# A change to a kernel

A Trainium2 kernel in raw Bass. Each change is traced through the code before it is run; then its result is given, and at the end why.

## The inputs

From the reference program:

~~~python
kernel_name = 'mk_decoder_postln_d4_seqx_r4_2deed3'
~~~

The reference program's inputs, by name, type and shape:

~~~text
x: float32 [4, 1024, 256]
ctx_1024: float32 [4, 77, 256]
fside_BxS2_0: float32 [4, 77]
L0_attn_W_qkv: float32 [768, 256]
L0_attn_b_qkv: float32 [768]
L0_attn_W_proj: float32 [256, 256]
L0_attn_b_proj: float32 [256]
L0_attn_s_act_qkv: float32 []
L0_attn_zp_act_qkv: float32 []
L0_attn_s_w_qkv: float32 [768]
L0_attn_zp_w_qkv: float32 [768]
L0_attn_s_attn: float32 []
L0_attn_zp_attn: float32 []
L0_attn_s_act_proj: float32 []
L0_attn_zp_act_proj: float32 []
L0_attn_s_w_proj: float32 [256]
L0_attn_zp_w_proj: float32 [256]
L0_xattn_Wq: float32 [256, 256]
L0_xattn_Wk: float32 [256, 256]
L0_xattn_Wv: float32 [256, 256]
L0_xattn_Wo: float32 [256, 256]
L0_ffn_wg: float32 [256, 8]
L0_ffn_w_gate: float32 [8, 256, 1024]
L0_ffn_w_down: float32 [8, 1024, 256]
L1_attn_Wq: float32 [256, 256]
L1_attn_bq: float32 [256]
L1_attn_Wk: float32 [256, 256]
L1_attn_bk: float32 [256]
L1_attn_Wv: float32 [256, 256]
L1_attn_bv: float32 [256]
L1_attn_q_scale: float32 [16]
L1_attn_q_bias: float32 [16]
L1_attn_k_scale: float32 [16]
L1_attn_k_bias: float32 [16]
L1_attn_v_scale: float32 [16]
L1_attn_v_bias: float32 [16]
L1_attn_Wo: float32 [256, 256]
L1_attn_bo: float32 [256]
L1_ffn_wqkv: float32 [2, 256, 1536]
L1_ffn_q_scale: float32 [2, 64]
L1_ffn_k_scale: float32 [2, 64]
L1_ffn_wo: float32 [2, 512, 256]
L1_ffn_ln_g: float32 [2, 256]
L1_ffn_ln_b: float32 [2, 256]
L1_ffn_w1: float32 [2, 256, 1364]
L1_ffn_b1: float32 [2, 1364]
L1_ffn_w2: float32 [2, 682, 256]
L1_ffn_b2: float32 [2, 256]
L2_attn_norm_w: float32 [256]
L2_attn_in_proj_w: float32 [1024, 256]
L2_attn_conv_w: float32 [512, 1, 4]
L2_attn_conv_b: float32 [512]
L2_attn_x_proj_w: float32 [96, 512]
L2_attn_dt_proj_w: float32 [512, 64]
L2_attn_dt_proj_b: float32 [512]
L2_attn_A_log: float32 [512, 16]
L2_attn_D: float32 [512]
L2_attn_out_proj_w: float32 [256, 512]
L2_xattn_W: float32 [256, 512]
L2_xattn_b: float32 [256]
L2_ffn_W_fc: float32 [1024, 256]
L2_ffn_W_proj: float32 [256, 1024]
L3_attn_Wq: float32 [256, 256]
L3_attn_bq: float32 [256]
L3_attn_Wk: float32 [256, 64]
L3_attn_bk: float32 [64]
L3_attn_Wv: float32 [256, 64]
L3_attn_bv: float32 [64]
L3_attn_Wc: float32 [64, 64]
L3_attn_We: float32 [64, 64]
L3_attn_Wo: float32 [256, 256]
L3_attn_bo: float32 [256]
L3_attn_gamma: float32 [256]
L3_attn_beta: float32 [256]
L3_xattn_Wq: float32 [256, 256]
L3_xattn_Wkv: float32 [256, 512]
L3_xattn_Wout: float32 [256, 256]
L3_xattn_bout: float32 [256]
L3_ffn_w_queries: float32 [256, 256]
L3_ffn_keys: float32 [4, 128, 2, 32]
L3_ffn_down_embed: float32 [4096, 256]
L3_ffn_up_embed: float32 [4096, 256]
L3_ffn_w_gate: float32 [512, 256]
L3_ffn_w_up: float32 [512, 256]
L3_ffn_w_down: float32 [256, 512]
~~~

## The kernel

This version passes the check below. Parts that the changes do not touch are left out, as marked.

~~~python
from contextlib import ExitStack, contextmanager
import concourse.bass as bass
from concourse import mybir
F32 = mybir.dt.float32
BF16 = mybir.dt.bfloat16
U32 = mybir.dt.uint32
U8 = mybir.dt.uint8
ALU = mybir.AluOpType
ACT = mybir.ActivationFunctionType
AX = mybir.AxisListType
P = 128
BATCH, SEQ, DIM = 4, 1024, 256
TOKENS = BATCH * SEQ
CTX = 77
# ... lines 15 to 17 left out
HEADS, HEAD = 16, 16
SLOT = 32
PACK = P // SLOT
# ... lines 21 to 23 left out
FAR = -float(2 ** 60)
# ... lines 25 to 29 left out
C_ROWS = C_SLOTS + P
C_PARTROW = C_ROWS + 1
# ... lines 32 to 39 left out
def step(nc, names):
# ... lines 41 to 51 left out
def in_order(eng, sem):
    count = [0]
    def then(instruction):
        count[0] += 1
# ... lines 56 to 63 stand in the diff
                sp.dma_start(dst, src).then_inc(loaded, 16)
            sp.wait_ge(loaded, 16 * len(pairs))
class Chip:
    def __init__(self, nc, ctx, io):
        self.nc, self.io, self.ctx = nc, io, ctx
# ... lines 69 to 77 left out
    def c(self, start, n=P):
        return self.const[:, start:start + n]
def add_norm(chip, toks, psum, product=None, ready=None, bias=None, affine=None, keeps=1.0, beside=None, zero_mean=False):
# ... lines 81 to 169 left out
def centre_products(chip, weights, biases=()):
# ... lines 171 to 179 left out
                def _(pe):
                    for n, bias in enumerate(biases):
                        for c in range(FC):
                            last = nc.tensor.matmul(bias_ps[:, n:n + 1], chip.c(C_MEAN), bias[:, c:c + 1], start=(c == 0), stop=(c == FC - 1))
                        last.then_inc(bias_means, 1)
            @block.vector
            def _(dve):
                then = in_order(dve, dve_step)
                for n, chunk in enumerate(chunks):
                    then(nc.vector.reduce_sum(means[:, n:n + 1], chunk, AX.X))
                then(nc.vector.tensor_scalar(means[:, :], means[:, :], 1.0 / DIM, None, ALU.mult))
                for n, chunk in enumerate(chunks):
                    then(nc.vector.tensor_scalar(chunk, chunk, means[:, n:n + 1], None, ALU.subtract))
                for n, bias in enumerate(biases):
                    dve.wait_ge(bias_means, n + 1)
                    then(nc.vector.tensor_scalar(bias, bias, bias_ps[:, n:n + 1], None, ALU.subtract))
def group_slice(g):
    return bass.ds(g * GROUP, GROUP)
def fake_quant(nc, then, tmp, level, src, scalars, out):
    inv, zero, scale = (scalars[:, n:n + 1] for n in range(3))
# ... lines 200 to 202 left out
PARTS = 3
PAIRS = [(0, 0), (0, 1), (0, 2), (1, 0), (1, 1), (2, 0)]
STACK = len(PAIRS) * HEAD
HALF_HEADS = P // HEAD
HALVES = SEQ // GROUP
PER_HALF = GROUP // P
# ... lines 209 to 215 left out
def split_attention(chip, mode, params, key_bias=None, norm=None, quant=None):
    nc, io = chip.nc, chip.io
    w, wo, b_qk, v_bias, bo = params
    quantised, normed, causal, cross = (mode == m for m in ("quant", "normed", "causal", "cross"))
    own, context, maxed = not cross, cross or causal, not quantised
    extra = PARTS if cross or quantised else 0
    max_row = STACK + extra
    rows = max_row + (PARTS if maxed else 0)
    scale = quant[:, 3:4] if quantised else HEAD ** -0.5
    sides = 2 if own else 1
# ... lines 226 to 296 left out
        for place, step_ in staggered(1, 1, 0) + (staggered(3 * (HGS // 2 * per_group) + 1, 0, 1) if has_next else []):
# ... lines 298 to 325 left out
        order = []
# ... lines 327 to 336 left out
        order, due, turned = [], {}, []
# ... lines 338 to 380 left out
    with ExitStack() as ctx:
        sb = lambda name, shape, dt=F32: ctx.enter_context(sbuf(nc, name, shape, dt))
        q_stack = sb("query_stack", [rows, HEADS, SEQ], BF16)
        ot = sb("heads_out", [P, 2, GROUP])
        joined = sb("joined_heads", [P, FC, SEQ])
        out_sq = sb("out_squares", [P, HALVES, FC, GROUP]) if own else None
        probs = sb("probs", [P, 2, 2, 2, GROUP])
        parts = sb("parts", [P, PARTS, SEQ], BF16)
# ... lines 389 to 393 left out
        inverse = sb("inverse", [P, raws, PER_HALF * PACK])
# ... lines 395 to 399 left out
        scratch = [nc.dram_tensor(f"{mode}_parts_{t}", (PARTS, DIM, SEQ), BF16).ap() for t in range(2)]
        if own:
            k_stack = sb("key_stack", [rows, HEADS, SEQ], BF16)
            v = sb("head_values", [P, TILES, HEADS, SLOT])
        if maxed:
            row_max = sb("row_max", [P, PACK, TILES, kinds])
# ... lines 406 to 408 left out
            top_dram = nc.dram_tensor(f"{mode}_top", (PARTS, PACK, SEQ), BF16).ap()
        if context:
            keys_c = sb("context_keys", [rows, HEADS, BATCH * CTX], BF16) if cross else None
            context_parts = nc.dram_tensor(f"{mode}_context_parts", (PARTS, DIM, BATCH * CTX), BF16).ap()
            keys_now = sb("context_keys_now", [rows, HEADS, CTX], BF16)
            values_c = sb("context_values", [CTX, BATCH, HEADS, HEAD])
            values_now = sb("context_values_now", [CTX, HEADS, SLOT])
# ... lines 416 to 451 stand in the diff
            place = {}
            for step_ in order:
                place[step_] = sum(1 for other in place if other[0] == step_[0])
            ring = {step_: r for r, step_ in enumerate(s for s in order if s[0] in ring_kinds)}
# ... lines 456 to 458 left out
            quick = b is None or cross
            raw_index = lambda step_: HALVES * step_[1] + step_[2]
            heads_of = lambda m: slice(m * HALF_HEADS, (m + 1) * HALF_HEADS)
            old_slots = HGS // 2 * per_group
# ... lines 463 to 473 stand in the diff
                k_of = lambda step_: prepared.index((step_[1], step_[2]))
                last_read = [max(r for s, r in ring.items() if s[0] in ("project", "vproj") and (s[1], s[2]) == which) for which in prepared]
                def split(eng, ops, then, step_):
                    _, m, nx, t = step_
                    count = sides * k_of(step_) + t
                    if normed:
# ... lines 480 to 482 left out
                    if count:
                        eng.wait_ge(written, 16 * PARTS * count)
# ... lines 485 to 488 left out
                    ops.tensor_tensor(parts[:, 2, :], own_f, parts[:, 1, :], ALU.subtract).then_inc(parts_ready, 1)
# ... lines 490 to 493 left out
                def _(pe):
# ... lines 495 to 508 left out
                    for step_ in order:
# ... lines 510 to 567 left out
                        elif kind == "scores":
# ... lines 569 to 577 left out
                            for i in range(2):
                                h = PACK * g + 2 * pair + i
                                k_rows = CTX if kt is None else P
                                keys = keys_now[0:rows, h, :] if kt is None else k_stack[0:rows, h, kt * P:(kt + 1) * P]
# ... lines 582 to 654 left out
                def _(act):
                    for step_ in order:
# ... lines 657 to 692 left out
                        elif kind == "scores":
# ... lines 694 to 700 left out
                            if quantised:
                                act.wait_ge(scores_read, e + 1)
                                nc.scalar.activation(dst, levels[:, e % 2, :, :], ACT.Exp, bias=quant[:, 4:5], scale=scale).then_inc(probs_ready, 1)
# ... lines 704 to 714 left out
                        elif kind == "out_squares":
                            j = step_[1]
                            act.wait_ge(ring_read, ring[("out_mean", j) if quantised else ("out", j, FC - 1)] + 1)
                            for c in range(FC):
                                nc.scalar.activation(out_sq[:, j, c, :], x_of(b_before, j, c), ACT.Square).then_inc(out_squared, 1)
                        elif kind == "out_root":
                            act.wait_ge(ring_read, ring[("out_var", HALVES - 1)] + 1)
                            nc.scalar.activation(chip.root[:, :, :], chip.root[:, :, :], ACT.Sqrt, bias=chip.eps[:, 0:1]).then_inc(out_root_ready, 1)
                        elif kind == "den_wide":
                            _, g, half = step_
                            act.wait_ge(ring_read, ring[("sums", g, half)] + 1)
                            nc.scalar.activation(wide_inverse[:, half % raws, :, :], inverse[:, half % raws, :].rearrange("p (n o) -> p n o", o=1)
                                                 .to_broadcast((P, PER_HALF * PACK, SLOT)), ACT.Copy).then_inc(wide_ready, 1)
                @block.vector
# ... lines 729 to 734 stand in the diff
                        if held in ring and kind != "normal":
                            r = ring[held]
# ... lines 737 to 739 left out
                        if kind == "stage" and quantised:
# ... lines 741 to 743 left out
                            fake_quant(nc, then, part, byte_room[:, 0:GROUP], x_of(batch_of(nx), piece // FC, piece % FC), quant[:, 8:11], part).then_inc(staged, 1)
                        elif kind == "project":
                            _, m, nx, t, j = step_
                            if k_of(step_):
                                dve.wait_ge(parts_ready, sides * k_of(step_))
                            factor = quant[:, 1:2] if quantised and t == 0 else 1.0
                            ts(features[:, t, j * GROUP:(j + 1) * GROUP], src, factor, b_qk[:, t, m:m + 1], ALU.mult, ALU.add).then_inc(ring_read, 1)
# ... lines 751 to 829 left out
                        elif kind == "out_inverse":
                            dve.wait_ge(out_root_ready, 1)
                            nc.vector.reciprocal(chip.root[:, :, :], chip.root[:, :, :]).then_inc(out_inverse_ready, 1)
# ... lines 833 to 840 left out
                        elif kind == "sums":
                            _, g, half = step_
                            nc.vector.reciprocal(inverse[:, half % raws, :], src[:, 0:PER_HALF * PACK]).then_inc(ring_read, 1)
                        elif kind == "scaled":
# ... lines 845 to 847 left out
                                dve.wait_ge(heads_joined[place[step_] % 2], 16 * PACK * (place[step_] // 2))
                            tt(out, raw_out[:, half % raws, :], src, ALU.mult).then_inc(ring_read, 1)
# ... lines 850 to 855 stand in the diff
                    tt, copy = nc.gpsimd.tensor_tensor, nc.gpsimd.tensor_copy
                    for step_ in order:
                        kind = step_[0]
                        if kind == "contexts":
# ... lines 860 to 864 left out
                            if cross:
                                copy(keys_now[:, own_heads, :], keys_c[:, own_heads, bass.ds(batch_of(nx) * CTX, CTX)]).then_inc(now_ready, 1)
                            copy(values_now[:, own_heads, 0:HEAD], values_c[:, bass.ds(batch_of(nx), 1), own_heads, :].rearrange("p o h d -> p (o h) d")).then_inc(now_ready, 1)
                        elif kind == "split" and not quick:
                            split(pool, nc.gpsimd, then, step_)
                        elif kind == "vaffine":
                            _, m, nx = step_
                            pool.wait_ge(v_scaled, k_of(step_) + 1)
                            every = v[:, :, heads_of(m), 0:HEAD]
# ... lines 874 to 879 stand in the diff
                        kind = step_[0]
                        if kind == "contexts" and not cross:
# ... lines 882 to 884 left out
                            for n, pair in enumerate(PAIRS):
                                source = context_parts[pair[1], m * P:(m + 1) * P, bass.ds(batch_of(nx) * CTX, CTX)]
                                sp.dma_start(keys_now[n * HEAD:(n + 1) * HEAD, heads_of(m), :], source.rearrange("(h r) t -> r h t", r=HEAD)).then_inc(keys_loaded, 16)
                        elif kind == ("split" if cross else "stack"):
# ... lines 889 to 892 left out
                            sp.wait_ge(parts_ready, count + 1)
                            stack_parts(nc, sp, scratch[t], parts[:, :, :], k_stack if t else q_stack, SEQ, t, m, written, stacked[m], 16 * PARTS * count)
                        elif kind == "turn":
# ... lines 896 to 899 left out
                            sp.dma_start(q_stack[max_row:rows, PACK * g:PACK * (g + 1), :], top_dram).then_inc(top_loaded, 16)
# ... lines 901 to 912 left out
                    for m, nx in prepared:
                        sp.wait_ge(stacked[m], 16 * len(PAIRS) * sides)
# ... lines 915 to 923 left out
        def batch(order, b, b_next, b_before=None, closes=True):
# ... lines 925 to 927 left out
            if b is not None and closes:
                with banks(nc, "norm_psum", [P, 8, GROUP], F32) as norm_ps:
                    add_norm(chip, [bass.ds(b * SEQ + j * GROUP, GROUP) for j in range(HALVES)], norm_ps,
                             product=(wo, lambda j, k: joined[:, k, j * GROUP:(j + 1) * GROUP]), bias=bo, zero_mean=not quantised)
        batch(first_order, None, 0)
        if cross:
            with nc.Fori(0, BATCH - 1) as b:
                batch(main_order(True), b, b + 1)
            batch(main_order(False), BATCH - 1, None)
        else:
            batch(own_order(True, False), 0, 1, closes=False)
# ... lines 939 to 952 stand in the diff
                for c in range(FC):
                    last = nc.tensor.matmul(ps[:, m, 0:width], w[:, 1, c, m * P:(m + 1) * P], chip.ctx_t[:, c, :], start=(c == 0), stop=(c == FC - 1))
                last.then_inc(projected, 1)
            for b in range(BATCH):
                for c in range(FC):
                    last = nc.tensor.matmul(ps[0:CTX, 2 + b, 0:DIM], chip.ctx_t[:, c, b * CTX:(b + 1) * CTX], w[:, 2, c, :], start=(c == 0), stop=(c == FC - 1))
                last.then_inc(projected, 1)
        @block.scalar
        def _(act):
            for m in range(FC):
                act.wait_ge(projected, m + 1)
                nc.scalar.activation(f[:, m, 0:width], ps[:, m, 0:width], ACT.Copy).then_inc(features_ready, 1)
            for b in range(BATCH):
                act.wait_ge(projected, FC + b + 1)
                nc.scalar.activation(values_c[:, b, :, :], ps[0:CTX, 2 + b, 0:DIM].rearrange("p (h d) -> p h d", d=HEAD), ACT.Copy).then_inc(values_ready, 1)
            act.wait_ge(values_ready, BATCH)
        @block.vector
        def _(dve):
# ... lines 971 to 976 left out
            for n, (src, dst, ready) in enumerate(jobs):
                m = n - len(jobs) + FC
                if m >= 0:
                    dve.wait_ge(features_ready, m + 1)
# ... lines 981 to 987 left out
        def _(sp):
            if key_bias is not None:
                sp.wait_ge(bias_parts, 1)
                at = nc.dram_tensor(f"{mode}_bias_parts", (PARTS, width), BF16).ap()
                sp.dma_start(at.rearrange("(o p) t -> o p t", o=1), parts[0:1, :, bias_at:bias_at + width]).then_inc(bias_written, 16)
                sp.wait_ge(bias_written, 16)
                for h in range(HEADS):
                    sp.dma_start(keys_c[STACK:STACK + PARTS, h, :], at).then_inc(stacked, 16)
            for m in range(FC):
                sp.wait_ge(parts_ready, m + 1)
                own_parts = parts[:, :, m * width:(m + 1) * width]
                if keys_c is not None:
                    stack_parts(nc, sp, scratch, own_parts, keys_c, width, 1, m, written, stacked, 16 * PARTS * m)
                else:
                    for p in range(PARTS):
                        sp.dma_start(scratch[p, m * P:(m + 1) * P, :], own_parts[:, p, :]).then_inc(written, 16)
# ... lines 1004 to 1010 stand in the diff
    wo = sb("split_wo", [P, FC, DIM])
    b_qk = sb("split_b", [P, 2, FC])
    bo = sb("split_bo", [P, FC])
    vb = sb("split_vb", [P, DIM]) if v_bias else None
# ... lines 1015 to 1021 stand in the diff
    with ExitStack() as ctx:
        sb = lambda name, shape: ctx.enter_context(sbuf(nc, name, shape, F32))
        params = load_split(chip, ctx, "L0_attn")
        w, wo, b_qk, _, _ = params
        ten = sb("scalars", [P, 8])
        quant = sb("quant", [P, 11])
        quant_x = quant[:, 8:11]
# ... lines 1029 to 1066 left out
        split_attention(chip, "quant", params, quant=quant)
def cross_attention(chip):
    nc, io = chip.nc, chip.io
    groups, per = BATCH * HGS, GROUP // P
    halves_of_heads = BATCH * FC
    ahead = 3
    max_row = STACK + PARTS
# ... lines 1074 to 1086 stand in the diff
        parts = sb("parts", [P, 2, PARTS, SEQ], BF16)
        raw_out = sb("raw_out", [P, 2, GROUP])
        inverse = sb("inverse", [P, 2, per * PACK])
        wide_inverse = sb("wide_inverse", [P, 2, per * PACK, SLOT])
# ... lines 1091 to 1093 left out
        features = chip.z[:, :, :, :].rearrange("p n c t -> p n (c t)")
        out_sq, root = chip.sq, chip.root
# ... lines 1096 to 1113 stand in the diff
        queries = lambda g, i: g // 2 % ahead * HALF_HEADS + g % 2 * PACK + i
        with banks(nc, "scores", [P, 4, GROUP], F32) as s_ps, banks(nc, "ring", [P, 3, GROUP], F32) as r_ps, banks(nc, "outputs", [P, GROUP], F32) as o_ps, step(
                nc, "parts_ready written stacked ring_ready ring_read top_ready top_written top_loaded scores_ready probs_ready outputs_added raw_ready "
                    "wide_ready joined_0 joined_1 out_squared out_root_ready out_inverse_ready dve_step pool_step") as (
                block, parts_ready, written, stacked, ring_ready, ring_read, top_ready, top_written, top_loaded, scores_ready, probs_ready, outputs_added, raw_ready,
                wide_ready, joined_0, joined_1, out_squared, out_root_ready, out_inverse_ready, dve_step, pool_step):
# ... lines 1120 to 1359 left out
def cross_order(groups, halves_of_heads, per):
# ... lines 1361 to 1392 left out
    order = []
    for n in range(min(n for n, _ in plan), max(n for n, _ in plan) + 1):
# ... lines 1395 to 1399 left out
        order += [("values", n - 1)] if 0 < n <= slots else []
        order += plan.get((n, 2), [])
    return order
def normed_attention(chip):
# ... lines 1404 to 1415 stand in the diff
                nc.tensor.matmul(mean_ps[:, :], chip.c(C_HEADMEAN), b_qk[:, :, :].rearrange("p t m -> p (t m)"),
                                 start=True, stop=True).then_inc(means_ready, 1)
            @block.vector
            def _(dve):
                then = in_order(dve, dve_step)
                heads = [w[:, :, :, :].rearrange("p t c (h d) -> p (t c h) d", d=HEAD), v_bias[:, :].rearrange("p (h d) -> p h d", d=HEAD)]
# ... lines 1422 to 1434 left out
def causal_attention(chip):
    with ExitStack() as ctx:
        params = load_split(chip, ctx, "L3_xattn", v_bias=False)
        centre_products(chip, [params[1]], [params[4]])
        split_attention(chip, "causal", params)
KV_HEADS = 4
REPEAT = HEADS // KV_HEADS
def linear_attention(chip):
    nc, io = chip.nc, chip.io
    with ExitStack() as ctx:
        sb = lambda name, shape: ctx.enter_context(sbuf(nc, name, shape, F32))
# ... lines 1446 to 1448 left out
        wo, bo = sb("linear_wo", [P, REPEAT, DIM]), sb("linear_bo", [P, FC])
# ... lines 1450 to 1459 left out
            def _(dve):
                nc.vector.tensor_scalar(bq[:, 1, :], bq[:, 0, :], 1.0, None, ALU.add).then_inc(set_, 1)
                nc.vector.memset(k_rows[:, :, :, :, :], 0.0).then_inc(set_, 1)
                nc.vector.memset(v_rows[:, :, :, :, HEAD + 1:], 0.0).then_inc(set_, 1)
                nc.vector.memset(v_rows[:, :, :, :, HEAD:HEAD + 1], 1.0).then_inc(set_, 1)
                dve.wait_ge(set_, 4)
# ... lines 1466 to 1469 left out
def linear_order():
# ... lines 1471 to 1475 left out
        at = slot * TILES * (m - 1)
# ... lines 1477 to 1500 left out
    order, chunks = [], TILES * BATCH
    for n in range(min(plan) // slot, max(plan) // slot + 1):
        live = lambda k, step_: [step_] if 0 <= k < chunks else []
        extra = [plan.get(slot * n + p, []) for p in range(slot)]
# ... lines 1505 to 1510 left out
def linear_stretch(chip, w, q_f, k_f, k_rows, v_rows, ot):
# ... lines 1512 to 1514 left out
    own = lambda g: slice(SLOT * g, SLOT * g + HEAD)
    per = PER_HALF
    order = linear_order()
# ... lines 1518 to 1521 left out
    with ExitStack() as ctx:
        sb = lambda name, shape: ctx.enter_context(sbuf(nc, name, shape, F32))
# ... lines 1524 to 1527 left out
        inverse, wide = sb("linear_inverse", [P, 2, KV_HEADS * REPEAT]), sb("linear_inverse_wide", [P, 2, KV_HEADS * REPEAT, SLOT])
# ... lines 1529 to 1658 left out
                            last = nc.tensor.matmul(out, w["wo"][:, r, c * P:(c + 1) * P], ot[:, r, part(j)], start=(r == 0), stop=(r == REPEAT - 1))
# ... lines 1660 to 1817 left out
    nc, io = chip.nc, chip.io
    with ExitStack() as ctx:
        rows = ctx.enter_context(sbuf(nc, "context_rows", [CTX, BATCH, DIM], F32))
# ... lines 1821 to 1831 left out
                def _(dve):
                    nc.vector.tensor_copy(stage[:, :, :], chip.ctx_t[:, :, bass.ds(b * CTX, CTX)]).then_inc(staged, 1)
                    nc.vector.tensor_copy(stage_rows[:, 0, :], rows[:, bass.ds(b, 1), :].rearrange("p o d -> p (o d)")).then_inc(staged, 1)
                    dve.wait_ge(staged, 2)
                @block.tensor
                def _(pe):
                    pe.wait_ge(staged, 2)
                    for j in range(halves):
                        for c in range(FC):
                            last = nc.tensor.matmul(ps[0:CTX, j, :], stage[:, c, :], chip.xt[:, c, tok(j)], start=(c == 0), stop=(c == FC - 1))
                        last.then_inc(products_ready, 1)
                @block.scalar
                def _(act):
                    for j in range(halves):
                        act.wait_ge(products_ready, j + 1)
                        nc.scalar.activation(h[:, j, :], ps[0:CTX, j, :], ACT.Gelu_apprx_tanh).then_inc(hidden_ready, 1)
# ... lines 1848 to 1850 left out
    nc, io = chip.nc, chip.io
    with ExitStack() as ctx:
        sb = lambda name, shape: ctx.enter_context(sbuf(nc, name, shape, F32))
# ... lines 1854 to 1862 left out
            def _(dve):
                nc.vector.reduce_sum(sums[:, :, :], chip.ctx_t[:, :, :].rearrange("p c (b s) -> p c b s", b=BATCH), AX.X).then_inc(sums_ready, 1)
                dve.wait_ge(shift_ready, FC)
                then = in_order(dve, dve_step)
                for c in range(FC):
                    then(nc.vector.tensor_scalar(shift[:, :, c], ps[:, c, :], 1.0 / CTX, bias[:, c:c + 1], ALU.mult, ALU.add))
            @block.tensor
            def _(pe):
                pe.wait_ge(sums_ready, 1)
                for c in range(FC):
                    for k in range(FC):
                        last = nc.tensor.matmul(ps[:, c, :], w[:, FC + k, c * P:(c + 1) * P], sums[:, k, :], start=(k == 0), stop=(k == FC - 1))
                    last.then_inc(shift_ready, 1)
# ... lines 1876 to 1878 left out
                def _(dve):
                    nc.vector.tensor_copy(shift_b[:, :], shift[:, bass.ds(b, 1), :].rearrange("p o c -> p (o c)")).then_inc(staged, 1)
                    dve.wait_ge(staged, 1)
# ... lines 1882 to 1885 left out
    nc, io = chip.nc, chip.io
# ... lines 1887 to 1889 left out
        sb = lambda name, shape: ctx.enter_context(sbuf(nc, name, shape, F32))
# ... lines 1891 to 2012 left out
CAPACITY = 2 * TOKENS // EXPERTS
TOKEN_TILES = TOKENS // P
SLOT_TILES = EXPERTS * CAPACITY // P
MAP_TILES = 8
def token_rows(chip, rows, logits, stored_rows, fetch_weights, zeros, whole, zeroed, rows_stored):
    nc, io = chip.nc, chip.io
    per = GROUP // P
    with ExitStack() as ctx:
# ... lines 2021 to 2023 left out
        pairs = TOKEN_TILES // 2
# ... lines 2025 to 2027 left out
            def _(pool):
                nc.gpsimd.memset(zeros[:, :], 0.0).then_inc(cleared, 1)
            @block.sync
            def _(sp):
                sp.dma_start(gate_w[:, :, :], io["L0_ffn_wg"].rearrange("(c p) e -> p c e", p=P)).then_inc(gate_loaded, 16)
                fetch_weights(sp, 0)
                for g in range(GROUPS):
                    sp.wait_ge(act_copied, g + 1)
                    sp.wait_ge(dve_copied, g + 1)
                    sp.dma_start(stored_rows[g * GROUP:(g + 1) * GROUP, :].rearrange("(t p) d -> p t d", p=P), rows[:, g * per:(g + 1) * per, :]).then_inc(rows_stored, 16)
                fetch_weights(sp, 1)
                sp.wait_ge(cleared, 1)
                for n in range(whole.shape[0]):
                    sp.dma_start(whole[n], zeros[:, :]).then_inc(zeroed, 16)
# ... lines 2042 to 2058 left out
            def _(act):
                for i in range(0, pairs, 2):
                    act.wait_ge(turned, i + 1)
                    nc.scalar.activation(rows[:, 2 * i:2 * i + 2, :].rearrange("p t d -> p (t d)"), turn_ps[:, i % 4, :], ACT.Copy).then_inc(act_copied, 1)
            @block.vector
            def _(dve):
                for i in range(1, pairs, 2):
                    dve.wait_ge(turned, i + 1)
                    nc.vector.tensor_copy(rows[:, 2 * i:2 * i + 2, :].rearrange("p t d -> p (t d)"), turn_ps[:, i % 4, :]).then_inc(dve_copied, 1)
                dve.wait_ge(logits_ready, 1)
                nc.vector.tensor_copy(logits[:, :, :], logit_ps[:, :, :]).then_inc(dve_copied, 1)
# ... lines 2070 to 2073 left out
        sb = lambda name, shape: ctx.enter_context(sbuf(nc, name, shape, F32))
# ... lines 2075 to 2170 left out
            def _(act):
                act.wait_ge(shifted, 2)
                nc.scalar.activation(ex[:, :, :], work[:, :, :], ACT.Exp).then_inc(exps_ready, 1)
                nc.scalar.activation(small[:, 2, :], small[:, 1, :], ACT.Exp).then_inc(exps_ready, 1)
# ... lines 2175 to 2188 left out
    nc, io = chip.nc, chip.io
# ... lines 2190 to 2195 left out
        sb = lambda name, shape, dt=F32: ctx.enter_context(sbuf(nc, name, shape, dt))
# ... lines 2197 to 2213 left out
def expert_stretch(chip, weights, fetch_weights, weights_loaded, source, target, stored_rows, produced, zeroed, all_zeroed, rows_stored):
# ... lines 2215 to 2217 left out
    per, parts = GROUP // P, CAPACITY // GROUP
# ... lines 2219 to 2234 left out
            def _(sp):
                for e in range(2, EXPERTS):
                    sp.wait_ge(y_ready, tiles * (e - 1))
                    fetch_weights(sp, e)
# ... lines 2239 to 2302 left out
            def _(act):
                for g in range(len(groups)):
                    if g >= 2:
                        act.wait_ge(y_ready, (g - 1) * per)
                    for n in range(ic):
                        m = g * ic + n
                        act.wait_ge(h_ready, m + 1)
                        nc.scalar.activation(h[:, g % 2, n, :], h_ps[:, m % 4, :], ACT.Gelu).then_inc(hidden_ready, 1)
# ... lines 2311 to 2334 left out
        sb = lambda name, shape: ctx.enter_context(sbuf(nc, name, shape, F32))
# ... lines 2336 to 2340 left out
        order = []
# ... lines 2342 to 2347 left out
            def _(sp):
                for g in range(GROUPS):
                    for k in range(2):
                        start = k * TOKENS + g * GROUP
                        sp.dma_start(got[:, g, k, :, :], produced[start:start + GROUP, :].rearrange("(t p) d -> p t d", p=P)).then_inc(fetched[g], 16)
# ... lines 2353 to 2428 left out
INNER = WIDE_HEADS * WIDE
DEPTH = 2
HIDDEN = DIM * 4 * 2 // 3
HC = -(-HIDDEN // P)
def local_transformer(chip):
    nc, io = chip.nc, chip.io
    with ExitStack() as ctx:
        sb = lambda name, shape: ctx.enter_context(sbuf(nc, name, shape, F32))
# ... lines 2437 to 2439 left out
            def _(act):
                nc.scalar.activation(inner[:, :, :], chip.xt[:, :, :], ACT.Copy).then_inc(copied, 1)
                act.wait_ge(copied, 1)
# ... lines 2443 to 2476 left out
def window_attention(chip, layer, inner, following):
    nc, io = chip.nc, chip.io
    H2, HP, half, late = 2 * WIDE_HEADS, WIDE_HEADS // 2, WIDE // 2, 3
    oc = INNER // P
    with ExitStack() as ctx:
        sb = lambda name, shape, dt=F32: ctx.enter_context(sbuf(nc, name, shape, dt))
        wqkv = sb("wide_w", [P, FC, 3 * INNER])
        wo = sb("wide_wo", [P, oc, DIM])
# ... lines 2485 to 2494 left out
        values = sb("wide_values", [P, 4, INNER])
# ... lines 2496 to 2507 left out
            def _(dve):
                for i in range(2):
                    nc.vector.tensor_copy(masks[:, i, 0, :], chip.c(C_FARN)).then_inc(set_, 1)
                    nc.vector.tensor_copy(masks[:, i, 1, :], chip.c(C_FART)).then_inc(set_, 1)
                wide = lambda t, d0: scales[:, t, d0:d0 + half].rearrange("p (o d) -> p o d", o=1).to_broadcast((P, TILES, half))
                for t in range(2):
                    for a in range(2):
                        for d0 in (0, half):
                            nc.vector.tensor_tensor(tables[:, a, :, t, d0:d0 + half], tables[:, a, :, t, d0:d0 + half], wide(t, d0 if a == 0 else half - d0),
                                                    ALU.mult).then_inc(set_, 1)
                dve.wait_ge(set_, 12)
# ... lines 2519 to 2521 left out
        both = lambda bank: bank.rearrange("p (h n) -> p h n", h=2)
# ... lines 2523 to 2531 left out
            def _(sp):
                for dst, src in following:
                    sp.dma_start(dst, src).then_inc(following_loaded, 16)
                sp.wait_ge(following_loaded, 16 * len(following))
# ... lines 2536 to 2807 left out
    io = chip.io
# ... lines 2809 to 2815 left out
        sb = lambda name, shape: ctx.enter_context(sbuf(nc, name, shape, F32))
# ... lines 2817 to 2826 left out
def gated_step(chip, weights, w2, w2_source, inner, now, following, h, h_next, gate, hidden, squares, st_ps, h_ps, y_ps):
# ... lines 2828 to 2830 left out
    pairs = [(j, n) for j in range(HALVES) for n in range(HC)]
    tok = lambda j: slice(now * SEQ + j * GROUP, now * SEQ + (j + 1) * GROUP)
    at = lambda j: following * SEQ + j * GROUP
    with step(nc, "shift_ready mean_ready centred squares_ready var_ready root_ready inverse_ready rstd_ready pair_ready gate_ready hidden_ready y_ready y_added w2_loaded dve_step") as (
# ... lines 2835 to 2838 left out
            def _(sp):
                sp.dma_start(w2[:, :, :], w2_source).then_inc(w2_loaded, 16)
                sp.wait_ge(w2_loaded, 16)
# ... lines 2842 to 2911 left out
        def _(dve):
# ... lines 2913 to 2926 left out
            def inverse(j):
# ... lines 2928 to 2958 left out
STATES, TAPS, RANK = 16, 4, 64
# ... lines 2960 to 2962 left out
    nc, io = chip.nc, chip.io
# ... lines 2964 to 2966 left out
        sb = lambda name, shape: ctx.enter_context(sbuf(nc, name, shape, F32))
# ... lines 2968 to 2989 left out
            def _(act):
                nc.scalar.activation(a_log[:, :, :], a_log[:, :, :], ACT.Exp).then_inc(exp_ready, 1)
            @block.vector
            def _(dve):
                dve.wait_ge(exp_ready, 1)
                then = in_order(dve, dve_step)
                then(nc.vector.tensor_scalar(a_log[:, :, :], a_log[:, :, :], -1.0, None, ALU.mult))
                then(nc.vector.memset(xs[:, :, 0:TAPS - 1], 0.0))
                then(nc.vector.tensor_copy(pick[:, :], whole_pick))
# ... lines 2999 to 3012 left out
def ssm_between(chip, closing, opening, w_in, norm_w, conv, per_feature, w_out, xs, gate, u, pre):
# ... lines 3014 to 3017 left out
    with ExitStack() as ctx:
# ... lines 3019 to 3029 left out
        with step(nc, "in_squared in_mean rms_ready h_ready in_ready in_copied y_ready summed squared var_ready root_ready inverse_ready rstd_ready dve_step") as (
# ... lines 3031 to 3115 left out
            def _(dve):
# ... lines 3117 to 3129 left out
                def inverse(g):
# ... lines 3131 to 3158 left out
def ssm_steps(chip, pre, per_feature, w_x, w_dt, states, u, dt, du_rows, b_rows, pick, kept):
    nc = chip.nc
    halves, rows = SEQ // GROUP, PARTS * 2 * STATES
    with ExitStack() as ctx:
        sb = lambda name, shape: ctx.enter_context(sbuf(nc, name, shape, F32))
# ... lines 3164 to 3170 left out
        with step(nc, "u_ready low_ready low_copied dt_ready shifted_ready size_ready exp_ready log_ready dt_done b_ready b_copied "
# ... lines 3172 to 3234 left out
            def _(pe):
# ... lines 3236 to 3253 left out
                for k in range(len(kept)):
                    if k:
                        pe.wait_ge(kept_ready, k)
                    row = STATES + 2 * k + 1
# ... lines 3258 to 3270 left out
def ssm_scan(chip, spare, a, pick, kept, states, u, dt, du_rows, b_rows, gate, per_feature):
    nc = chip.nc
    halves = SEQ // GROUP
    with ExitStack() as ctx:
        sb = lambda name, shape: ctx.enter_context(sbuf(nc, name, shape, F32))
# ... lines 3276 to 3284 left out
        with step(nc, "rows_by_act rows_by_pool out_spread decay_ready added_ready state_ready even_term odd_term summed sums_read gated dve_step") as (
                block, rows_by_act, rows_by_pool, out_spread, decay_ready, added_ready, state_ready, even_term, odd_term, summed, sums_read, gated, dve_step):
            @block.tensor
            def _(pe):
                def spread_out(i):
# ... lines 3290 to 3293 left out
                    row = STATES + i % STATES
# ... lines 3295 to 3380 left out
KEYS, TOP, SIDES, RHEADS, RDIM = 128, 8, 2, 4, 32
# ... lines 3382 to 3388 left out
PER_CHUNK = BLOCKS // CHUNKS
# ... lines 3390 to 3402 left out
        at = CYCLE * g
# ... lines 3404 to 3445 left out
        at = CYCLE * g + 13
# ... lines 3447 to 3458 left out
def retrieval_ffn(chip):
    nc, io = chip.nc, chip.io
# ... lines 3461 to 3469 left out
    with ExitStack() as ctx:
        sb = lambda name, shape, dt=F32: ctx.enter_context(sbuf(nc, name, shape, dt))
        wq, keys = sb("query_w", [P, FC, SIDES * P]), sb("product_keys", [P, SIDES, RHEADS * KEYS])
# ... lines 3473 to 3478 left out
        rows = sb("r_rows", [P, 2, DIM])
        scratch = sb("r_scratch", [P, 2, DIM])
# ... lines 3481 to 3504 left out
        with step(nc, "search_loaded down_loaded mlp_loaded up_loaded ring_ready bank_read_0 bank_read_1 bank_read_2 dots_ready dots_active weights_ready blended lanes_ready "
# ... lines 3506 to 3514 left out
            def written(eng, use, *which):
# ... lines 3516 to 3518 left out
            def _(sp):
                sp.dma_start(wq[:, :, :], io["L3_ffn_wq"].rearrange("(c p) n -> p c n", p=P)).then_inc(search_loaded, 16)
                sp.dma_start(keys[:, :, :], io["L3_ffn_keys"]).then_inc(search_loaded, 16)
                sp.dma_start(wg[:, :, :], io["L3_ffn_wg"].rearrange("(c p) n -> p c n", p=P)).then_inc(mlp_loaded, 16)
                sp.dma_start(wu[:, :, :], io["L3_ffn_wu"].rearrange("(c p) n -> p c n", p=P)).then_inc(mlp_loaded, 16)
                sp.dma_start(wd[:, :, :], io["L3_ffn_wd"].rearrange("(c p) n -> p c n", p=P)).then_inc(mlp_loaded, 16)
                sp.dma_start(down[:, :, :], io["L3_ffn_down"]).then_inc(down_loaded, 16)
                sp.dma_start(up[:, :, :], io["L3_ffn_up"]).then_inc(up_loaded, 16)
            @block.gpsimd
            def _(pool):
                for i in range(FETCHED_TILES):
                    pool.wait_ge(decoded, searched[fetched_tile(i)] + 1)
                    for n in range(PICKS):
                        k = PICKS * i + n
                        if k >= GOT_ROWS and n % RELEASE == 0:
                            pool.wait_ge(summed, k - GOT_ROWS + RELEASE)
                        nc.gpsimd.indirect_dma_start(out=got[:, k % GOT_ROWS, :], out_offset=None, in_=io["L3_ffn_tables"],
                                                     in_offset=bass.IndirectOffsetOnAxis(ap=index[:, i % FETCHED, n:n + 1], axis=0)).then_inc(arrived[k % GOT_ROWS], 16)
# ... lines 3537 to 3719 left out
                def then(instruction):
                    dve.wait_ge(dve_step, made(instruction))
# ... lines 3722 to 3936 left out
    keys = np.zeros((RHEADS, RDIM, SIDES, RHEADS, KEYS), f)
# ... lines 3938 to 3949 left out
        chip = Chip(nc, ctx, io)
        chip.ctx_t = ctx.enter_context(sbuf(nc, "context", [P, FC, BATCH * CTX], F32))
# ... lines 3952 to 3955 left out
            def _(dve):
                for dst, src in ((chip.id_bf, C_ID), (chip.far_t, C_FART), (chip.far_n, C_FARN)):
                    nc.vector.tensor_copy(dst[:, :], chip.c(src)).then_inc(copied, 1)
                dve.wait_ge(copied, 3)
        for layer in layers:
# ... lines 3961 to 3963 left out
            def _(sp):
                sp.dma_start(out.rearrange("(c p) t -> p c t", p=P), chip.xt[:, :, :]).then_inc(stored, 16)
                sp.wait_ge(stored, 16)
def constants():
    import numpy as np
    row, col = np.arange(P)[:, None], np.arange(P)[None, :]
# ... lines 3970 to 3991 left out
    io = {"x": np.ascontiguousarray(a["x"].reshape(TOKENS, DIM).T), "constants": constants(),
          "ctx_t": np.ascontiguousarray(a["ctx_1024"].reshape(-1, DIM).T), "ctx": a["ctx_1024"].reshape(-1, DIM),
          "epsilons": np.tile(np.array([1e-5, 1e-6, 1.0, 0.0], f), (P, 1))}
# ... lines 3995 to 4011 left out
    norm = np.stack([np.stack([np.tile(a[f"L1_attn_{n}_{s}"], HALF_HEADS) for s in ("scale", "bias")], axis=1) for n in "qk"], axis=1)
# ... lines 4013 to 4036 left out
    both = np.zeros((P, P), f)
# ... lines 4038 to 4055 left out
    io = {k: nc.dram_tensor("in_" + k, v.shape, mybir.dt.from_np(v.dtype), kind="ExternalInput").ap() for k, v in arrays.items()}
# ... lines 4057 to 4060 left out
~~~

## The check

Each version is built for the chip and then run in the instruction-level simulator with its race detector on. The run must end, and the outputs must be finite and agree with the reference within bounds. A version can fail by a data race, a semaphore race, a deadlock, NaN or inf, wrong values, a read of memory that it has not written, or a refusal by the build. The simulator fills memory that was never written with NaN and refuses most reads of bytes that still belong to an earlier tile.

## Change 1, to the kernel above

~~~diff
--- before.py
+++ after.py
@@ -56,8 +56,14 @@
         instruction.then_inc(sem, 1)
         eng.wait_ge(sem, count[0])
     return then
-def load(nc, pairs):
-    with step(nc, "loaded") as (block, loaded):
+def load(nc, pairs, fills=()):
+    with step(nc, "loaded filled") as (block, loaded, filled):
+        if fills:
+            @block.vector
+            def _(dve):
+                for buffer, value in fills:
+                    nc.vector.memset(buffer, value).then_inc(filled, 1)
+                dve.wait_ge(filled, len(fills))
         @block.sync
         def _(sp):
             for dst, src in pairs:
@@ -416,36 +422,25 @@
         if normed:
             head_root = sb("head_root", [P, sides, TILES, HALF_HEADS])
             value_root = sb("value_root", [P, TILES, HALF_HEADS])
-        with step(nc, "set set_by_pool dve_step") as (block, set_, set_by_pool, dve_step):
-            fills = [(q_stack[STACK:rows, :, :], 1.0)] if extra else []
-            fills += [(k_stack[STACK:rows, :, :], 1.0), (v[:, :, :, HEAD + 1:], 0.0), (v[:, :, :, HEAD:HEAD + 1], 1.0)] if own else []
-            fills += [((keys_c if cross else keys_now)[STACK:rows, :, :], 1.0), (values_now[:, :, HEAD + 1:], 0.0),
-                      (values_now[:, :, HEAD:HEAD + 1], 1.0)] if context else []
-            fills += [(row_max[:, :, :, :], FAR)] if maxed else []
-            @block.gpsimd
-            def _(pool):
-                for n, (buffer, value) in enumerate(fills[0::2]):
-                    if n:
-                        pool.wait_ge(set_by_pool, n)
-                    nc.gpsimd.memset(buffer, value).then_inc(set_by_pool, 1)
-            @block.vector
-            def _(dve):
-                for buffer, value in fills[1::2]:
-                    nc.vector.memset(buffer, value).then_inc(set_, 1)
-                if fills[1::2]:
-                    dve.wait_ge(set_, len(fills[1::2]))
-                dve.wait_ge(set_by_pool, len(fills[0::2]))
-                if quantised:
-                    then = in_order(dve, dve_step)
-                    zero, zero_bf, row = inverse[:, 0, 0:1], parts[:, 0, 0:1], inverse[:, 0, 1:2]
-                    then(nc.vector.tensor_copy(zero, quant[:, 2:3]))
-                    then(nc.vector.memset(row, 0.0))
-                    for p in range(PARTS):
-                        then(nc.vector.tensor_copy(zero_bf, zero))
-                        then(nc.vector.tensor_tensor(zero, zero, zero_bf, ALU.subtract))
-                        then(nc.vector.scalar_tensor_tensor(out=row, in0=zero_bf, scalar=chip.c(C_PARTROW + p, 1), in1=row,
-                                                            op0=ALU.mult, op1=ALU.add))
-                    then(nc.vector.tensor_scalar(k_stack[STACK:rows, :, :], k_stack[STACK:rows, :, :], row[STACK:rows, :], None, ALU.mult))
+        pool_fills = [(k_stack[STACK:rows, :, :], 1.0)] if own and not quantised else []
+        pool_fills += [(q_stack[STACK:rows, :, :], 1.0)] if extra else []
+        pool_fills += [(v[:, :, :, HEAD + 1:], 0.0), (v[:, :, :, HEAD:HEAD + 1], 1.0)] if own else []
+        pool_fills += [(keys_now[STACK:rows, :, :], 1.0), (values_now[:, :, HEAD + 1:], 0.0), (values_now[:, :, HEAD:HEAD + 1], 1.0)] if context else []
+        def fill_by_vector(dve, then):
+            if maxed:
+                then(nc.vector.memset(row_max[:, :, :, :], FAR))
+        def fill_key_rows(dve, then, written):
+            zero, zero_bf, row = inverse[:, 0, 0:1], parts[:, 0, 0:1], inverse[:, 0, 1:2]
+            dve.wait_ge(written, 16 * PARTS * sides)
+            then(nc.vector.memset(k_stack[STACK:rows, :, :], 1.0))
+            then(nc.vector.tensor_copy(zero, quant[:, 2:3]))
+            then(nc.vector.memset(row, 0.0))
+            for p in range(PARTS):
+                then(nc.vector.tensor_copy(zero_bf, zero))
+                then(nc.vector.tensor_tensor(zero, zero, zero_bf, ALU.subtract))
+                then(nc.vector.scalar_tensor_tensor(out=row, in0=zero_bf, scalar=chip.c(C_PARTROW + p, 1), in1=row,
+                                                    op0=ALU.mult, op1=ALU.add))
+            then(nc.vector.tensor_scalar(k_stack[STACK:rows, :, :], k_stack[STACK:rows, :, :], row[STACK:rows, :], None, ALU.mult))
         if context:
             context_stacks(chip, mode, params, key_bias, joined, parts, context_parts, keys_c, values_c)
         def attend(order, b, b_next, b_before, s_ps, r_ps, o_ps):
@@ -463,11 +458,11 @@
             with step(nc, "staged now_ready keys_loaded squares_ready v_squares v_summed roots_ready inverse_ready root_wide affine_ready v_scaled v_done "
                           "parts_ready written stacked_0 stacked_1 ring_ready ring_read top_ready top_written top_loaded scores_ready "
                           "scores_read probs_ready outputs_added raw_ready wide_ready scaled_ready joined_0 joined_1 "
-                          "out_squared out_root_ready out_inverse_ready dve_step pool_step") as (
+                          "out_squared out_root_ready out_inverse_ready dve_step pool_step filled") as (
                     block, staged, now_ready, keys_loaded, squares_ready, v_squares, v_summed, roots_ready, inverse_ready, root_wide, affine_ready, v_scaled, v_done,
                     parts_ready, written, stacked_0, stacked_1, ring_ready, ring_read, top_ready, top_written, top_loaded, scores_ready,
                     scores_read, probs_ready, outputs_added, raw_ready, wide_ready, scaled_ready, joined_0, joined_1,
-                    out_squared, out_root_ready, out_inverse_ready, dve_step, pool_step):
+                    out_squared, out_root_ready, out_inverse_ready, dve_step, pool_step, filled):
                 stacked, heads_joined = (stacked_0, stacked_1), (joined_0, joined_1)
                 x = lambda c, j: stage[:, j, c, :]
                 x_of = lambda batch_, j, c: chip.xt[:, c, bass.ds(batch_ * SEQ + j * GROUP, GROUP)]
@@ -729,6 +724,8 @@
                 def _(dve):
                     then = in_order(dve, dve_step)
                     tt, ts, copy = nc.vector.tensor_tensor, nc.vector.tensor_scalar, nc.vector.tensor_copy
+                    if b is None:
+                        fill_by_vector(dve, then)
                     for step_ in order:
                         kind = step_[0]
                         held = ("normal",) + step_[1:] if kind == "scaled" else step_
@@ -850,6 +847,8 @@
                             if quantised:
                                 dve.wait_ge(ring_read, r + 1)
                                 fake_quant(nc, then, out, byte_room[:, 0:GROUP], out, quant[:, 5:8], out).then_inc(scaled_ready, 1)
+                    if b is None and quantised:
+                        fill_key_rows(dve, then, written)
                 @block.gpsimd
                 def _(pool):
                     then = in_order(pool, pool_step)
@@ -874,6 +873,16 @@
                             wide = lambda n: norm[1][:, n, :].rearrange("p (o u d) -> p o u d", o=1, u=1).to_broadcast((P, TILES, HALF_HEADS, HEAD))
                             then(tt(every, every, wide(0), ALU.mult))
                             tt(every, every, wide(1), ALU.add).then_inc(v_done, 1)
+                    if b is None:
+                        if normed:
+                            pool.wait_ge(v_done, sum(1 for step_ in order if step_[0] == "vaffine"))
+                        if context:
+                            pool.wait_ge(now_ready, sum(1 for step_ in order if step_[0] == "contexts"))
+                        for n, (buffer, value) in enumerate(pool_fills):
+                            if n:
+                                pool.wait_ge(filled, n)
+                            nc.gpsimd.memset(buffer, value).then_inc(filled, 1)
+                        pool.wait_ge(filled, len(pool_fills))
                 @block.sync
                 def _(sp):
                     for step_ in order:
@@ -939,14 +948,19 @@
             with nc.Fori(1, BATCH - 1) as b:
                 batch(own_order(True, True), b, b + 1, b - 1, closes=False)
             batch(own_order(False, True), BATCH - 1, None, BATCH - 2)
-def context_stacks(chip, mode, params, key_bias, f, parts, scratch, keys_c, values_c):
+def context_stacks(chip, mode, params, key_bias, f, parts, scratch, keys_c, values_c, beside=None):
     nc = chip.nc
     w = params[0]
     width = BATCH * CTX
     with banks(nc, "context_psum", [P, 2 + BATCH, GROUP], F32) as ps, step(
-            nc, "projected features_ready parts_ready bias_parts written bias_written stacked values_ready dve_step") as (
-            block, projected, features_ready, parts_ready, bias_parts, written, bias_written, stacked, values_ready, dve_step):
+            nc, "projected features_ready parts_ready bias_parts written bias_written stacked values_ready dve_step filled") as (
+            block, projected, features_ready, parts_ready, bias_parts, written, bias_written, stacked, values_ready, dve_step, filled):
         bias_at = 2 * width
+        if beside is not None:
+            @block.gpsimd
+            def _(pool):
+                nc.gpsimd.memset(beside, 1.0).then_inc(filled, 1)
+                pool.wait_ge(filled, 1)
         @block.tensor
         def _(pe):
             for m in range(FC):
@@ -1004,7 +1018,7 @@
             sp.wait_ge(written, 16 * PARTS * FC)
             if keys_c is not None:
                 sp.wait_ge(stacked, 16 * (len(PAIRS) * FC + (HEADS if key_bias is not None else 0)))
-def load_split(chip, ctx, layer, v_bias=True):
+def load_split(chip, ctx, layer, v_bias=True, more=(), fills=()):
     nc, io = chip.nc, chip.io
     sb = lambda name, shape: ctx.enter_context(sbuf(nc, name, shape, F32))
     w = sb("split_w", [P, 3, FC, DIM])
@@ -1015,7 +1029,7 @@
     load(nc, [(w[:, t, :, :], io[layer + "_w"][t].rearrange("(c p) m -> p c m", p=P)) for t in range(3)] + [
         (wo[:, :, :], io[layer + "_wo"].rearrange("(c p) n -> p c n", p=P)),
         (b_qk[:, :, :], io[layer + "_b"]), (bo[:, :], io[layer + "_bo"])]
-        + ([(vb[:, :], io[layer + "_vb"].partition_broadcast(P))] if v_bias else []))
+        + ([(vb[:, :], io[layer + "_vb"].partition_broadcast(P))] if v_bias else []) + list(more), fills)
     return w, wo, b_qk, vb, bo
 def quantised_attention(chip):
     nc, io = chip.nc, chip.io
@@ -1074,13 +1088,13 @@
     rows = max_row + PARTS
     with ExitStack() as ctx:
         sb = lambda name, shape, dt=F32: ctx.enter_context(sbuf(nc, name, shape, dt))
-        w, wo, _, _, _ = load_split(chip, ctx, "L0_xattn", v_bias=False)
         key_bias = sb("key_bias", [1, BATCH * CTX])
-        load(nc, [(key_bias[:, :], io["key_bias"])])
+        keys = sb("context_keys", [rows, HEADS, BATCH * CTX], BF16)
+        values = sb("context_values", [CTX, BATCH, HEADS, SLOT])
+        w, wo, _, _, _ = load_split(chip, ctx, "L0_xattn", v_bias=False, more=[(key_bias[:, :], io["key_bias"])],
+                                    fills=[(keys[STACK:rows, :, :], 1.0), (values[:, :, :, HEAD + 1:], 0.0), (values[:, :, :, HEAD:HEAD + 1], 1.0)])
         centre_products(chip, [wo])
         q_stack = sb("query_stack", [rows, ahead * HALF_HEADS, SEQ], BF16)
-        keys = sb("context_keys", [rows, HEADS, BATCH * CTX], BF16)
-        values = sb("context_values", [CTX, BATCH, HEADS, SLOT])
         joined = sb("joined_heads", [P, 2, FC, SEQ])
         ot = sb("heads_out", [P, 2, GROUP])
         probs = sb("probs", [P, 2, 2, 2, GROUP])
@@ -1096,18 +1110,8 @@
         scratch = nc.dram_tensor("cross_parts", (2, PARTS, P, SEQ), BF16).ap()
         top_dram = nc.dram_tensor("cross_top", (2, PARTS, PACK, SEQ), BF16).ap()
         context_parts = nc.dram_tensor("cross_context_parts", (PARTS, DIM, BATCH * CTX), BF16).ap()
-        with step(nc, "set set_by_pool") as (block, set_, set_by_pool):
-            @block.gpsimd
-            def _(pool):
-                nc.gpsimd.memset(q_stack[STACK:rows, :, :], 1.0).then_inc(set_by_pool, 1)
-            @block.vector
-            def _(dve):
-                nc.vector.memset(keys[STACK:rows, :, :], 1.0).then_inc(set_, 1)
-                nc.vector.memset(values[:, :, :, HEAD + 1:], 0.0).then_inc(set_, 1)
-                nc.vector.memset(values[:, :, :, HEAD:HEAD + 1], 1.0).then_inc(set_, 1)
-                dve.wait_ge(set_, 3)
-                dve.wait_ge(set_by_pool, 1)
-        context_stacks(chip, "cross", (w,), key_bias[:, :], joined[:, 0, :, :], parts[:, 0, :, :], context_parts, keys, values[:, :, :, 0:HEAD])
+        context_stacks(chip, "cross", (w,), key_bias[:, :], joined[:, 0, :, :], parts[:, 0, :, :], context_parts, keys, values[:, :, :, 0:HEAD],
+                       beside=q_stack[STACK:rows, :, :])
         order = cross_order(groups, halves_of_heads, per)
         ring = {step_: r for r, step_ in enumerate(s for s in order if s[0] in ("project", "max", "turn", "sums", "normal", "out", "out_var", "out_spread"))}
         x = lambda b, j, c: chip.xt[:, c, b * SEQ + j * GROUP:b * SEQ + (j + 1) * GROUP]
@@ -1404,12 +1408,12 @@
     nc, io = chip.nc, chip.io
     with ExitStack() as ctx:
         sb = lambda name, shape: ctx.enter_context(sbuf(nc, name, shape, F32))
-        params = load_split(chip, ctx, "L1_attn")
-        w, _, b_qk, v_bias, _ = params
         norm = sb("head_norm", [P, 2, 2])
         norm_v = sb("value_norm", [P, 2, HEAD])
         means = sb("head_means", [P, (3 * FC + 1) * HEADS])
-        load(nc, [(norm[:, :, :], io["L1_attn_norm"]), (norm_v[:, :, :].rearrange("p n d -> p (n d)"), io["L1_attn_norm_v"].partition_broadcast(P))])
+        params = load_split(chip, ctx, "L1_attn", more=[(norm[:, :, :], io["L1_attn_norm"]),
+                                                        (norm_v[:, :, :].rearrange("p n d -> p (n d)"), io["L1_attn_norm_v"].partition_broadcast(P))])
+        w, _, b_qk, v_bias, _ = params
         with banks(nc, "bias_means", [P, 2 * FC], F32) as mean_ps, step(nc, "means_ready dve_step") as (block, means_ready, dve_step):
             @block.tensor
             def _(pe):
~~~

### Trace

1. The hunks, in order.
- `load`: new `fills`, new semaphore `filled`, a VectorE block of memsets beside the DMAs.
- `split_attention`: the step "set set_by_pool dve_step" goes. `pool_fills`, `fill_by_vector` and `fill_key_rows` replace it. They touch `q_stack`, `k_stack`, `keys_now` rows `STACK:rows`, `v`, `values_now`, `row_max`, `inverse`, `parts`.
- `attend`: new semaphore `filled`.
- VectorE head: `fill_by_vector` when `b is None`.
- VectorE tail: `fill_key_rows` when `b is None and quantised`.
- GpSimd tail: waits on `v_done` and `now_ready`, then the `pool_fills` chain.
- `context_stacks`: new `beside`, a GpSimd memset with `filled`.
- `load_split` (two hunks): passes `more` and `fills` to `load`.
- `cross_attention`: `keys` and `values` are allocated earlier and filled inside `load`; `key_bias` joins that load.
- `cross_attention`: its set step goes; `q_stack[STACK:rows]` becomes `beside`.
- `normed_attention`: two loads merge into one.

2. Numbers. `STACK` = 6 × 16 = 96. Quant: `extra` 3, not `maxed`, `rows` 99, `sides` 2. Normed and causal: `extra` 0, `max_row` 96, `rows` 99, `sides` 2. `cross_attention`: `max_row` 99, `rows` 102. It calls `context_stacks` itself; the printed callers of `split_attention` pass "quant" and "causal", and `normed_attention`'s call is left out. The change from `keys_c` to `keys_now` in the fill matters only for a call with "cross", and none is printed.

3. `load` with fills. Only `cross_attention` passes any: three memsets on `keys[96:102]`, `values[..., 17:]` and `values[..., 16:17]`. The three regions are disjoint, and the DMAs write `w`, `wo`, `b_qk`, `bo`, `key_bias`. `dve.wait_ge(filled, len(fills))` waits for 3, the full count. `sp.wait_ge(loaded, 16 * len(pairs))` is 16 × 7 = 112 here and 16 × 9 = 144 for the normed layer, each the full count. The later DMA onto `keys_c[STACK:STACK + PARTS, h, :]` sits two steps on, after `centre_products`, so the ones land first, as they did from the removed step. The same buffers are live at the peak; only their order changes.

4. `beside`. GpSimd writes `q_stack[96:102]` with 1.0 and then `pool.wait_ge(filled, 1)`. It is an SBUF write from partition 96, the same instruction as the removed one. `context_stacks` is handed `joined`, `parts`, `keys`, `values` and never `q_stack` otherwise, so nothing in that step meets it.

5. What the removed set step gave. It finished every fill before `context_stacks` and before `batch(first_order, None, 0)`. Now the fills share a step with `first_order`. Does that step read or write the filled bytes? The lines that build `first_order` are left out. `batch(own_order(True, False), 0, 1, closes=False)` follows with b = 0, so the scores of batch 0 belong to the next step, which starts after `pool.wait_ge(filled, len(pool_fills))`.

6. `fill_by_vector`. `then(nc.vector.memset(row_max[:, :, :, :], FAR))` is the first VectorE instruction, and `then` waits on `dve_step` for its completion. Later VectorE writes to `row_max` are therefore ordered. The count moves inside the same `then`, so later `dve_step` waits stay consistent.

7. `fill_key_rows`, the wait. `dve.wait_ge(written, 16 * PARTS * sides)` is 16 × 3 × 2 = 96. `split` counts `count = sides * k_of(step_) + t` and waits `16 * PARTS * count` on `written`, so each split adds 48. Is 96 the whole count? `own_order` carries `staggered(1, 1, 0)` and a second `staggered(..., 0, 1)` under `has_next`. Read as (start, m, nx), batch b prepares its own half m = 1 and the next batch's half m = 0. Then the first step prepares one pair only, with counts 0 and 1, and `written` ends at 96. The wait is the final value and cannot be met early. The body of `stack_parts` is left out; the constant agrees with the printed counts.

8. `fill_key_rows`, the buffers. `zero_bf` is `parts[:, 0, 0:1]`, which the scratch DMAs read; the wait at 96 covers both sets of reads. With `quick` true for `b is None`, the GpSimd branch `kind == "split" and not quick` is skipped, and SP issues the DMAs only after `sp.wait_ge(parts_ready, count + 1)`, so the split writes are complete too. `zero` and `row` lie in `inverse[:, 0, 0:2]`, written here before being read: copy from `quant[:, 2:3]`, memset 0.0. Every instruction passes through `then`. `k_stack[96:99]` is memset, then scaled by `row[96:99]`, both starting at partition 96. In quant mode `pool_fills` leaves `k_stack` out, so it has one writer. In the printed context case the stack DMAs write rows `n * HEAD:(n + 1) * HEAD` for n up to 5, that is 0 to 95.

9. The GpSimd tail in quant mode. Fills: `q_stack[96:99]`, `v[..., 17:]`, `v[..., 16:17]`. Fill n waits `filled >= n`, one increment each, final wait 3. No wait stands before fill 0, so the memsets overlap VectorE's "vproj" writes. The printed view of values is `v[:, :, heads_of(m), 0:HEAD]`, columns 0 to 15; the fills take 16 to 31. The bytes are disjoint. The "vproj" line itself is left out.

10. The tail in normed mode. One `v_done` increment is printed per "vaffine" step, and the wait sums those steps, 1 for one prepared pair. Fills `k_stack[96:99]` and the two `v` pads follow. `q_stack[96:99]` has no fill, before or after, since `extra` is 0; the "turn" DMA writes it.

11. The tail in causal mode. `pool.wait_ge(now_ready, sum(...))` counts "contexts" steps. Without `cross` one copy per step increments `now_ready`, onto `values_now[:, own_heads, 0:HEAD]`. With one such step the wait is 1, the final value, so no two increments compete for it. Six fills follow: `k_stack[96:99]`, two on `v`, `keys_now[96:99]`, two on `values_now` columns 16 to 31. SP's DMAs write `keys_now` rows 0 to 95 only. Could a "max" step in the first order read `keys_now[0:rows]` or `k_stack[0:rows]` before these land? The only printed reads over `0:rows` are in the "scores" branch. A maximum taken over the max rows would need `q_stack[96:99]`, which only the later "turn" writes, so such a matmul stops at `max_row` = 96, below the filled rows.

12. The normed load. `norm`, `norm_v`, `means` are allocated before `load_split`; `w, b_qk, v_bias` are unpacked after it and read in the following step.

13. Weighing. No printed line shows an unordered overlap, a wait short of its full count, or a read before a fill. The riskiest new access is the write to `parts[:, 0, 0:1]` in `fill_key_rows`, closed by `dve.wait_ge(written, 16 * PARTS * sides)` at 96. Next come the GpSimd memsets on `v` and `values_now`, disjoint by column. The remaining risk lies in the unseen contents of `first_order`. The version is expected to pass.

Verdict before the run: it passes the check (chance of passing: 77 in 100).

### Result

The version passed the check. It also gave the right result on a Trainium2 chip.

## Why change 1 passed

A near version failed with a data race:

~~~text
RaceCondition: Serialization hazard (Pool instruction with Q7 core 0 writing SBUF partitions 96-111 then Pool instruction with Q7 core 6 writing SBUF partitions 96-111): the earlier instruction is Pool instruction #5 and engine Pool is only synchronized with Pool instructions through #4 when the current instruction issues; two Q7 cores both reading, or both writing, the same 16 SBUF partitions at the same time can corrupt data and hang the Pool engine (seen on trn2 hardware). Make the Pool engine wait for the earlier instruction's completion before it issues the current one.
Earlier instruction:
[cut]
~~~

From that version to this one:

~~~diff
--- before.py
+++ after.py
@@ -875,5 +875,11 @@
                             tt(every, every, wide(1), ALU.add).then_inc(v_done, 1)
                     if b is None:
-                        for buffer, value in pool_fills:
+                        if normed:
+                            pool.wait_ge(v_done, sum(1 for step_ in order if step_[0] == "vaffine"))
+                        if context:
+                            pool.wait_ge(now_ready, sum(1 for step_ in order if step_[0] == "contexts"))
+                        for n, (buffer, value) in enumerate(pool_fills):
+                            if n:
+                                pool.wait_ge(filled, n)
                             nc.gpsimd.memset(buffer, value).then_inc(filled, 1)
                         pool.wait_ge(filled, len(pool_fills))
~~~

The tight place is the GpSimd tail, where memsets follow one another across start partitions. The near version ran `pool_fills` back to back. Its message names two Pool instructions, Q7 core 0 and then core 6, both writing partitions 96-111, with Pool synchronized only through #4. The message does not name the buffers. The pair is likely a write starting at partition 0 next to a fill on `[STACK:rows]`, which starts at 96. The bytes may be disjoint: the message's rule is about two cores on the same 16 partitions.

`pool.wait_ge(filled, n)` makes each memset wait for the previous one to complete. The `v_done` and `now_ready` waits do this for the Pool instruction ahead of fill 0. The earlier passing kernel had the same guard in `pool.wait_ge(set_by_pool, n)` and in its separate step.

The write-against-write rule comes from the message. The Trainium skill, "GPSIMD Engine Reference", says that consecutive Pool instructions are no barrier between cores. The near version on a chip: not run.

The trace in hindsight. The forecast was right, by an incomplete cause. Steps 9 to 11 closed the GpSimd memsets on disjoint columns. They quoted the `filled`, `v_done` and `now_ready` waits only as counts, and never named the hazard between Q7 cores that the `filled` and `v_done` waits close. Step 13 therefore ranked `parts[:, 0, 0:1]` first. The counts 96, 99, 102, 112 and 144 recompute. Steps 2, 5, 7, 9 and 11 rested on left-out lines. Step 7 guessed the meaning of `staggered`'s arguments, and step 11 guessed where a "max" matmul stops. The pass settles that `first_order` reads no unfilled bytes and that the wait on `written` at 96 is sound.

To carry over. When GpSimd memsets move behind other GpSimd work or are chained, check that a wait for the completion of any earlier Pool instruction, or an explicit drain, stands ahead of each wherever start partitions differ and both write the same 16 partitions. Disjoint columns do not close that check.
